# Issue of the x loads in the output phase: residual tiles moved to the Activation queue, and the lead of the layer-norm row loads

A Trainium2 kernel in raw Bass for eight cores, reviewed for correctness before it was run.

## The reference

~~~python
import numpy as np
import jax
import jax.numpy as jnp
def _softmax(x, axis=-1):
    return jax.nn.softmax(x, axis=axis)
def _gelu(x):
    return jax.nn.gelu(x, approximate=True)
def _silu(x):
    return jax.nn.silu(x)
def _sigmoid(x):
    return jax.nn.sigmoid(x)
def _layernorm(x, axis=-1, eps=1e-5):
    m = jnp.mean(x, axis=axis, keepdims=True)
    v = jnp.var(x, axis=axis, keepdims=True)
    return (x - m) / jnp.sqrt(v + eps)
def _scatter_add(tgt, idx, src, axis=0):
    return tgt.at[idx].add(src)
def _segment_sum(src, seg, n):
    return jax.ops.segment_sum(src, seg, n)
kernel_name = 'mk_recurrent_d1_jaxref_2048_8c30a0'
def setup_inputs(seed: int = 0):
    np.random.seed(seed)
    _w = jnp.asarray
    def _L0_attn_setup():
        import jax, jax.numpy as jnp
        import numpy as np
        B, S, H, D = (2, 4096, 16, 128)
        HID = H * D
        C = 128
        EPS = 1e-06
        key = jax.random.key(seed)
        ks = jax.random.split(key, 9)
        sc = 0.02
        w = lambda k: jax.random.normal(k, (HID, HID), jnp.float32) * sc
        return {'x': jax.random.normal(ks[0], (B, S, HID), jnp.float32), 'Wq': w(ks[1]), 'bq': jnp.zeros((HID,), jnp.float32), 'Wk': w(ks[2]), 'bk': jnp.zeros((HID,), jnp.float32), 'Wv': w(ks[3]), 'bv': jnp.zeros((HID,), jnp.float32), 'Wo': w(ks[4]), 'bo': jnp.zeros((HID,), jnp.float32)}
    _L0_attn_in = _L0_attn_setup()
    def _L0_ffn_setup():
        import jax, jax.numpy as jnp
        import numpy as np
        EPS = 1e-05
        key = jax.random.key(seed)
        k1, k2 = jax.random.split(key)
        B, S, D_IN, D_OUT = (8, 2048, 2048, 2048)
        x = jax.random.normal(k1, (B, S, D_IN), dtype=jnp.float32)
        W = jax.random.normal(k2, (D_IN, D_OUT), dtype=jnp.float32)
        ln_w = jnp.ones((D_IN,), dtype=jnp.float32)
        ln_b = jnp.zeros((D_IN,), dtype=jnp.float32)
        return {'x': x, 'W': W, 'ln_w': ln_w, 'ln_b': ln_b}
    _L0_ffn_in = _L0_ffn_setup()
    _d = {
        "L0_attn_x": _L0_attn_in["x"],
        "L0_attn_Wq": _L0_attn_in["Wq"],
        "L0_attn_bq": _L0_attn_in["bq"],
        "L0_attn_Wk": _L0_attn_in["Wk"],
        "L0_attn_bk": _L0_attn_in["bk"],
        "L0_attn_Wv": _L0_attn_in["Wv"],
        "L0_attn_bv": _L0_attn_in["bv"],
        "L0_attn_Wo": _L0_attn_in["Wo"],
        "L0_attn_bo": _L0_attn_in["bo"],
        "L0_ffn_W": _L0_ffn_in["W"],
        "L0_ffn_ln_w": _L0_ffn_in["ln_w"],
        "L0_ffn_ln_b": _L0_ffn_in["ln_b"],
    }
    _x0 = _d["L0_attn_x"]
    _d["L0_attn_x"] = jax.random.normal(jax.random.fold_in(jax.random.key(seed), 1), (8, 4096, 2048), dtype=_x0.dtype)
    del _x0
    return _d
def reference(L0_attn_x, L0_attn_Wq, L0_attn_bq, L0_attn_Wk, L0_attn_bk, L0_attn_Wv, L0_attn_bv, L0_attn_Wo, L0_attn_bo, L0_ffn_W, L0_ffn_ln_w, L0_ffn_ln_b):
    def _L0_attn_ref(x, Wq, bq, Wk, bk, Wv, bv, Wo, bo):
        import jax, jax.numpy as jnp
        import numpy as np
        B, S, H, D = (2, 4096, 16, 128)
        HID = H * D
        C = 128
        EPS = 1e-06
        Bx, Sx, hid = x.shape
        NC = Sx // C
        q = (x @ Wq + bq).reshape(Bx, Sx, H, D)
        k = (x @ Wk + bk).reshape(Bx, Sx, H, D)
        v = (x @ Wv + bv).reshape(Bx, Sx, H, D)
        qf = jax.nn.elu(q) + 1.0
        kf = jax.nn.elu(k) + 1.0
        qf = qf.reshape(Bx, NC, C, H, D)
        kf = kf.reshape(Bx, NC, C, H, D)
        vc = v.reshape(Bx, NC, C, H, D)
        kv = jnp.einsum('bnchd,bnche->bnhde', kf, vc)
        kv_ex = jnp.cumsum(kv, axis=1) - kv
        ksum = kf.sum(axis=2)
        ksum_ex = jnp.cumsum(ksum, axis=1) - ksum
        inter = jnp.einsum('bnchd,bnhde->bnche', qf, kv_ex)
        z_inter = jnp.einsum('bnchd,bnhd->bnch', qf, ksum_ex)
        A = jnp.einsum('bnchd,bnkhd->bnhck', qf, kf)
        causal = jnp.tril(jnp.ones((C, C), dtype=bool))
        A = jnp.where(causal[None, None, None], A, 0.0)
        intra = jnp.einsum('bnhck,bnkhe->bnche', A, vc)
        z_intra = jnp.swapaxes(A.sum(-1), 2, 3)
        out = (inter + intra) / (z_inter + z_intra + EPS)[..., None]
        out = out.reshape(Bx, Sx, hid)
        return out @ Wo + bo
    def _L0_ffn_ref(x, W, ln_w, ln_b):
        import jax, jax.numpy as jnp
        import numpy as np
        EPS = 1e-05
        mean = jnp.mean(x, axis=-1, keepdims=True)
        var = jnp.mean(jnp.square(x - mean), axis=-1, keepdims=True)
        xn = (x - mean) * jax.lax.rsqrt(var + EPS) * ln_w + ln_b
        scale = jnp.mean(jnp.abs(W))
        Wq = jnp.clip(jnp.round(W / scale), -1.0, 1.0)
        Wq = jax.lax.stop_gradient(Wq - W) + W
        return jnp.einsum('bsi,io->bso', xn, Wq)
    x = L0_attn_x
    xn = _layernorm(x, axis=-1)
    s = _L0_attn_ref(xn, L0_attn_Wq, L0_attn_bq, L0_attn_Wk, L0_attn_bk, L0_attn_Wv, L0_attn_bv, L0_attn_Wo, L0_attn_bo)
    g = _silu(_L0_ffn_ref(xn, L0_ffn_W, L0_ffn_ln_w, L0_ffn_ln_b))
    x = x + s * g
    return x
~~~

## The kernel before

This version passed the check below.

Parts that the change does not touch are left out, as marked.

~~~python
import numpy as np
import ml_dtypes
from contextlib import ExitStack
import concourse.bass as bass
import concourse.mybir as mybir
from concourse.bass_utils import run_bass_kernel_spmd
F32 = mybir.dt.float32
BF16 = mybir.dt.bfloat16
AF = mybir.ActivationFunctionType
ALU = mybir.AluOpType
AX = mybir.AxisListType.X
S = 4096
D = 2048
H = 16
T = 1024
NP = S // T
NT = D // 128
MT = T // 128
EPS_LN = 1e-5
EPS_AT = 1e-6
N_CORES = 8
NG = 160
QK0 = 32
FO0 = 96
NCHUNK = 20
LAST_SLOT = 68
NB = 3
VP = 258
VM = H // 2 * VP
HC = 129
SCALE_SLOT = 18
def tern_slot(hb):
    return 21 + 2 * hb
TERN_AT = {tern_slot(hb): hb for hb in range(32)}
C_AT = {tern_slot(8 * n + 7) + 2: n for n in range(4)}
B_AT = {tern_slot(8 * n + 7) + 3: n for n in range(4)}
def abs_step(a):
    return 16 + 2 * a if a < 8 else QK0 + 2 * (a - 8) + 1
ABS_AT = {abs_step(a): a for a in range(16)}
def ln_step(p, m):
    return 122 + 4 * m if p == 0 else 108 + 6 * m
LN_AT = [{ln_step(p, m): (p + 1) * MT + m for m in range(MT)} if p + 1 < NP else {}
         for p in range(NP)]
def of_fo(i):
    n, m = divmod(i - FO0, 16)
    return n, m % 8, m >= 8
def turn_of_banks():
# ... lines 48 to 58 left out
TURN = turn_of_banks()
PLACE = {what: k for k, what in enumerate(TURN)}
# ... lines 61 to 64 left out
def slot_units(t):
    hh, r = divmod(t, 4)
    def head(h, s):
        return (h, s) if 0 <= h < H else None
    if r == 0:
        return head(hh - 2, 1), head(hh - 1, 0), None
# ... lines 71 to 75 left out
def build_nc():
    nc = bass.Bass("TRN2", target_bir_lowering=False, dynamic_dma_scratch_size=8192)
    x_in = nc.dram_tensor("x", [S, D], F32, kind="ExternalInput")
    y_out = nc.dram_tensor("y", [S, D], F32, kind="ExternalOutput")
    wv_in = nc.dram_tensor("w_v", [4, 128, 8192], F32, kind="ExternalInput")
    wqk_in = nc.dram_tensor("w_qk", [8, 128, 8192], F32, kind="ExternalInput")
    wo_in = nc.dram_tensor("w_o", [4, 128, 8192], F32, kind="ExternalInput")
    wf_in = nc.dram_tensor("w_f", [4, 128, 8192], F32, kind="ExternalInput")
    bq_in = nc.dram_tensor("b_q", [128, NT], F32, kind="ExternalInput")
    bk_in = nc.dram_tensor("b_k", [128, NT], F32, kind="ExternalInput")
    bv_in = nc.dram_tensor("b_v", [128, D], F32, kind="ExternalInput")
    bo_in = nc.dram_tensor("b_o", [128, D], F32, kind="ExternalInput")
    lnw_in = nc.dram_tensor("lnw", [128, NT], F32, kind="ExternalInput")
    lnb_in = nc.dram_tensor("lnb", [128, NT], F32, kind="ExternalInput")
    identb_in = nc.dram_tensor("identb", [128, 128], BF16, kind="ExternalInput")
    maskb_in = nc.dram_tensor("maskb", [128, 128], BF16, kind="ExternalInput")
    wscf = nc.dram_tensor("wscf", [4, 128, 8192], BF16, kind="Internal")
    with ExitStack() as ctx:
        e_ = ctx.enter_context
        def sb(name, shape, dt, cx=None):
            return (cx or ctx).enter_context(nc.sbuf_tensor(name, shape, dt))
# ... lines 97 to 100 left out
        brow = [sb(f"brow{i}", [128, 512], F32) for i in range(2)]
        xy = [sb(f"xy{i}", [128, 512], F32) for i in range(4)]
        identb = sb("identb_s", [128, 128], BF16)
        maskb = sb("maskb_s", [128, 128], BF16)
# ... lines 105 to 148 left out
        pj = [e_(nc.psum_tensor(f"pj{i}", [128, 512], F32)) for i in range(NB)]
        px = [e_(nc.psum_tensor(f"px{i}", [128, 512], F32)) for i in range(2)]
        pa = e_(nc.psum_tensor("pa", [128, 512], F32))
        po = e_(nc.psum_tensor("po", [128, 512], F32))
        pz = e_(nc.psum_tensor("pz", [128, 512], F32))
        pxt = [t.ap().bitcast(BF16) for t in px]
        ptr = pxt + [t.ap().bitcast(BF16) for t in (pa, po)]
        def sem(name):
            return e_(nc.semaphore(name))
# ... lines 158 to 161 left out
        s_xt = [sem(f"xt{i}") for i in range(2)]
        s_xr = [sem(f"xr{i}") for i in range(4)]
        s_ys = [sem(f"ys{i}") for i in range(4)]
        s_br = [sem(f"br{i}") for i in range(2)]
        s_kt = [sem(f"kt{i}") for i in range(4)]
# ... lines 167 to 193 left out
        s_vev = sem("vev")
        s_fev = sem("fev")
        s_oev = sem("oev")
        s_yd = sem("yd")
        s_am = sem("am")
        s_ch = sem("ch")
        s_st = sem("st")
        s_nrm = sem("nrm")
        s_bn = sem("bn")
        s_xn = sem("xn")
        s_ter = sem("ter")
        s_wsum = sem("wsum")
        s_thr = sem("thr")
        INI_ALL = 5 * 16
        def xbuf(p):
            return big[(2 * p) % 3]
        def vbuf(p):
            return big[(2 * p + 1) % 3]
        def outs(p, h, s):
            return bass.AP(vbuf(p), s * 4 * VM + h * 128,
                           [[MT * VM, 128], [VM, 4], [1, 128]])
        def kv_out(u, j):
            if j < 3:
                return px[u % 2][:, j * HC:(j + 1) * HC]
            return pz[:, u % 2 * HC:(u % 2 + 1) * HC]
        def o_out(j):
            if j < 3:
                return po[:, j * HC:(j + 1) * HC]
            return pz[:, 2 * HC:3 * HC]
        def blocks(ap):
            return ap.rearrange("p (j c) -> p j c", c=128)
        block = e_(nc.Block())
        @block.sync
        def _(sync):
            def load_first(m):
                if m >= 4:
                    sync.wait_ge(s_xn, m - 3)
                sync.dma_start(out=xfirst[m % 4][:, :],
                               in_=x_in[m * 128:(m + 1) * 128, :]
                               ).then_inc(s_x[m % 4], 16)
            def load_x(g):
                if g % MT == 0:
                    sync.wait_ge(s_nrm, g // MT * 32)
                    for b in range(4):
                        sync.wait_ge(s_ot[b], 16 * 8 * (g // MT))
                sync.wait_ge(s_xn, g - 1)
                sync.dma_start(out=xln[g % 2][:, :],
                               in_=x_in[g * 128:(g + 1) * 128, :]
                               ).then_inc(s_x[g % 2], 16)
            def transpose_x(g):
                p, m = divmod(g, MT)
                if m == 0:
                    sync.wait_ge(s_mm, (p - 1) * NG)
                sync.wait_ge(s_xn, g + 1)
                sync.dma_start_transpose(
                    out=xbuf(p)[:, 0:NT * T].rearrange(
                        "p (i t) -> p i t", t=T)[:, :, m * 128:(m + 1) * 128],
                    in_=xn[g % 2][:, :]).then_inc(s_xt[g % 2], 16)
            def load_bias(p, e):
                k = p * 8 + e
                if 2 <= e < 6:
                    sync.wait_ge(s_vev, p * 32 + (e - 1) * 8)
                elif e >= 6:
                    sync.wait_ge(s_oev, p * 32 + (e - 5) * 8)
                elif p > 0:
                    sync.wait_ge(s_oev, (p - 1) * 32 + (e + 3) * 8)
                src = (bv_in, bo_in)[e // 4]
                n = e % 4
                sync.dma_start(
                    out=brow[k % 2][:, :],
                    in_=src[:, n * 512:(n + 1) * 512]
                    ).then_inc(s_br[k % 2], 16)
            def transpose_k(u, p, h, s):
                sync.wait_ge(s_kq, p * 64 + h * 4 + 2 + s + 1)
                if u >= 4:
                    sync.wait_ge(s_kv, u - 3)
                sync.dma_start_transpose(out=blocks(ktok[u % 4][:, :]),
                                         in_=kh[h % 2][:, s * 512:(s + 1) * 512]
                                         ).then_inc(s_kt[u % 4], 16)
            def transpose_out(u, p, h, s):
                sync.wait_ge(s_nrm, u + 1)
                sync.dma_start_transpose(out=outs(p, h, s), in_=otok[u % 4][:, :]
                                         ).then_inc(s_ot[u % 4], 16)
            def load_piece(k):
                n, q = divmod(k % 16, 4)
                if k < 2:
                    sync.wait_ge(s_xn, MT)
                elif k < 18:
                    sync.wait_ge(s_abs, k - 1)
                else:
                    sync.wait_ge(s_wst[k % 2], 16 * ((k - 16) // 2))
                sync.dma_start(out=stg[k % 2][:, :],
                               in_=wf_in[n, :, q * D:(q + 1) * D]
                               ).then_inc(s_stg[k % 2], 16)
            def store_piece(b):
                n, q = divmod(b, 4)
                sync.wait_ge(s_wp, 2 * b + 2)
                sync.dma_start(out=wscf[n, :, q * D:(q + 1) * D],
                               in_=wpr[b % 2][:, 0:D]
                               ).then_inc(s_wst[b % 2], 16)
            def load_xr(p, n, m):
                k = (p * 4 + n) * 8 + m
                if k >= 4:
                    sync.wait_ge(s_ys[k % 4], 16 * (k // 4))
                g = p * MT + m
                sync.dma_start(out=xy[k % 4][:, :],
                               in_=x_in[g * 128:(g + 1) * 128, n * 512:(n + 1) * 512]
                               ).then_inc(s_xr[k % 4], 16)
            def ternary(i):
                t = i - QK0
                if i == 13:
                    sync.wait_ge(s_mm, 12)
                    load_piece(0)
                    load_piece(1)
                if i - 1 in ABS_AT:
                    load_piece(ABS_AT[i - 1] + 2)
                if t - 1 in TERN_AT and TERN_AT[t - 1] % 2 == 1:
                    store_piece(TERN_AT[t - 1] // 2)
                if t - 2 in TERN_AT and TERN_AT[t - 2] % 2 == 1:
                    b = TERN_AT[t - 2] // 2
                    if b < 14:
                        load_piece(b + 18)
            load_first(0)
            load_first(1)
            load_bias(0, 0)
            sync.wait_ge(s_w[0][1], 16)
            load_first(2)
            sync.wait_ge(s_w[0][2], 16)
            load_first(3)
            load_bias(0, 1)
            for m in range(4, MT):
                load_first(m)
            for p in range(NP):
                for i in range(NG):
                    if QK0 <= i <= QK0 + LAST_SLOT:
                        t = i - QK0
                        z = slot_units(t)[0]
                        if z:
                            transpose_out(unit(p, *z), p, *z)
                        if i < FO0 and t % 4 >= 2:
                            transpose_k(unit(p, t // 4, t % 2), p, t // 4, t % 2)
                    if p == 0:
                        ternary(i)
                    if i in (8, 16, 24, 32):
                        load_bias(p, i // 8 + 1)
                    if i < FO0:
                        continue
                    n, m, o = of_fo(i)
                    if not o and m < 4:
                        load_xr(p, n, m)
                    if o and 2 <= m < 6:
                        load_xr(p, n, m + 2)
                    if i + 5 in LN_AT[p]:
                        load_x(LN_AT[p][i + 5])
                    if i - 2 in LN_AT[p] and p > 0:
                        transpose_x(LN_AT[p][i - 2])
                    if o and m == 7:
                        if n < 2:
                            load_bias(p, 6 + n)
                        elif p + 1 < NP:
                            load_bias(p + 1, n - 2)
        @block.gpsimd
        def _(gpsimd):
            def load_chunk(c):
                p, ci = divmod(c, NCHUNK)
                sl = c % 3
                if c >= 3:
                    gpsimd.wait_ge(s_mm, 8 * (c - 2))
                if ci < 4:
                    src = wv_in[ci, :, :]
                elif ci < 12:
                    src = wqk_in[ci - 4, :, :]
                elif ci % 2 == 0:
                    n = (ci - 12) // 2
                    src = wscf[n, :, :]
                    if p == 0:
                        gpsimd.wait_ge(s_wst[0], 16 * (2 * n + 2))
                        gpsimd.wait_ge(s_wst[1], 16 * (2 * n + 2))
                else:
                    src = wo_in[(ci - 12) // 2, :, :]
                for j in range(4):
                    gpsimd.dma_start(out=ring[sl][:, j * D:(j + 1) * D],
                                     in_=src[:, j * D:(j + 1) * D]
                                     ).then_inc(s_w[sl][j], 16)
            def store_y(k):
                pn, m = divmod(k, 8)
                p, n = divmod(pn, 4)
                g = p * MT + m
                gpsimd.wait_ge(s_yd, k + 1)
                gpsimd.dma_start(
                    out=y_out[g * 128:(g + 1) * 128, n * 512:(n + 1) * 512],
                    in_=xy[k % 4][:, :]).then_inc(s_ys[k % 4], 16)
            load_chunk(0)
            gpsimd.wait_ge(s_xn, 5)
            load_chunk(1)
            gpsimd.wait_ge(s_mm, 6)
            load_chunk(2)
            for p in range(NP):
                for i in range(NG):
                    c = p * NCHUNK + (i + 1) // 8 + 2
                    if i % 8 == 7 and c < NP * NCHUNK:
                        load_chunk(c)
                    k = p * NG + i - 1
                    if k > FO0 and (k % NG == NG - 1 or i - 1 >= FO0):
                        n, m, o = of_fo(k % NG)
                        if o:
                            store_y((k // NG * 4 + n) * 8 + m)
            store_y(NP * 32 - 1)
            for i in range(4):
                gpsimd.wait_ge(s_ys[i], 16 * (NP * 32 // 4))
        @block.scalar
        def _(scalar):
            chain = 0
            def chained(i):
                nonlocal chain
                chain += 1
                i.then_inc(s_aseq, 1)
                scalar.wait_ge(s_aseq, chain)
            def ln_rs(g):
                i = g % 2
                p, m = divmod(g, MT)
                r2c = (p % 2) * MT + m
                scalar.wait_ge(s_bn, g + 1)
                chained(scalar.activation(lst[i][:, 0:1], mv[i][:, 1:2], AF.Ln,
                                          bias=eps_ln[:, :]))
                scalar.activation(lst[i][:, 1:2], lst[i][:, 0:1], AF.Exp, scale=-0.5
                                  ).then_inc(s_r, 1)
                chained(scalar.activation(lst[i][:, 2:3], lst[i][:, 0:1], AF.Exp,
                                          scale=-1.0))
                chained(scalar.activation(lst[i][:, 3:4], mv[i][:, 1:2], AF.Ln,
                                          bias=eps_ln[:, :], scale=lst[i][:, 2:3]))
                scalar.activation(r2[:, r2c:r2c + 1], lst[i][:, 3:4], AF.Exp,
                                  scale=-0.5).then_inc(s_r2, 1)
            def evict_qk(p, t):
                h, r = divmod(t, 4)
                j = p * 64 + t
                b = (bq, bk)[r // 2]
                scalar.wait_ge(s_mm, p * NG + QK0 + t + 1)
                bank = pj[PLACE["g", p * NG + QK0 + t] % NB]
                if j >= 2:
                    scalar.wait_ge(s_kq, j - 1)
                if p > 0 and t < 2:
                    scalar.wait_ge(s_yd, p * 32)
                scalar.activation(ee[j % 2][:, :], bank[:, :], AF.Exp,
                                  bias=b[:, h:h + 1])
                scalar.activation(er[j % 2][:, :], bank[:, :], AF.Relu,
                                  bias=b[:, h:h + 1]).then_inc(s_evq, 1)
            def state_first(u, h):
                if u % 2 == 1:
                    scalar.wait_ge(s_st, u)
                elif u >= 32:
                    scalar.wait_ge(s_st, u - 30)
                if u >= 2:
                    scalar.wait_ge(s_out, u - 1)
                scalar.copy(kvb[u % 2][:, 0:HC], state[:, h * HC:(h + 1) * HC]
                            ).then_inc(s_s0, 1)
            def state_rest(u):
                scalar.wait_ge(s_ch, u + 1)
                scalar.copy(kvb[u % 2][:, HC:4 * HC], ch[:, :]).then_inc(s_s13, 1)
            def attention(p, t):
                _, a, kv = slot_units(t)
                if a:
                    state_first(unit(p, *a), a[0])
                if kv:
                    state_rest(unit(p, *kv))
            def silu(p, n, m):
                j = (p * 4 + n) * 8 + m
                scalar.wait_ge(s_fev, j + 1)
                if j >= 8:
                    scalar.wait_ge(s_yd, j - 7)
                scalar.activation(sg[m][:, :], tf[j % 2][:, :], AF.Silu
                                  ).then_inc(s_silu, 1)
            def abs_piece(a):
                scalar.wait_ge(s_stg[a % 2], 16 * (a // 2 + 1))
                scalar.activation(stg[a % 2][:, :], stg[a % 2][:, :], AF.Abs,
                                  accum_out=wstat[:, a:a + 1]).then_inc(s_abs, 1)
            def weigh_piece(hb):
                b = hb // 2
                scalar.wait_ge(s_ter, hb + 1)
                for i in range(2):
                    c0 = (hb % 2) * 1024 + i * 512
                    k = (2 * hb + i) % 16
                    last = scalar.activation(
                        wpr[b % 2][:, c0:c0 + 512],
                        tern[b % 4][:, c0:c0 + 512], AF.Copy, scale=lnw[:, k:k + 1])
                last.then_inc(s_wp, 1)
            def ternary(i):
                t = i - QK0
                if i in ABS_AT:
                    abs_piece(ABS_AT[i])
                if t - 1 in TERN_AT:
                    weigh_piece(TERN_AT[t - 1])
                if t in C_AT:
                    n = C_AT[t]
                    scalar.wait_ge(s_cmm, n + 1)
                    if n > 0:
                        scalar.wait_ge(s_bmm, n)
                    scalar.copy(c3[0:3, :], pj[PLACE["c", n] % NB][0:3, :]
                                ).then_inc(s_c3, 1)
                if t in B_AT:
                    n = B_AT[t]
                    scalar.wait_ge(s_bmm, n + 1)
                    scalar.copy(c_b[:, n * 512:(n + 1) * 512],
                                pj[PLACE["b", n] % NB][:, :]).then_inc(s_cb, 1)
            def copy_x(m):
                p = m // MT
                for half in range(2):
                    scalar.wait_ge(s_tr, 2 * m + half + 1)
                    last = scalar.copy(
                        xbuf(p)[:, 0:NT * T].rearrange("p (i t) -> p i t", t=T)[
                            :, half * 8:half * 8 + 8,
                            m % MT * 128:(m % MT + 1) * 128],
                        blocks(ptr[(2 * m + half) % 4][:, :]))
                last.then_inc(s_xc, 1)
            scalar.dma_start(out=identb[:, :], in_=identb_in[:, :]).then_inc(s_id, 16)
            scalar.dma_start(out=maskb[:, :], in_=maskb_in[:, :]).then_inc(s_ini, 16)
            scalar.dma_start(out=bq[:, :], in_=bq_in[:, :]).then_inc(s_ini, 16)
            scalar.dma_start(out=bk[:, :], in_=bk_in[:, :]).then_inc(s_ini, 16)
            scalar.dma_start(out=lnw[:, :], in_=lnw_in[:, :]).then_inc(s_ini, 16)
            scalar.dma_start(out=lnb[:, :], in_=lnb_in[:, :]).then_inc(s_ini, 16)
            scalar.wait_ge(s_vini, 1)
            scalar.activation(first_ln[:, :], eps_ln[:, :], AF.Ln)
            ln_rs(0)
            for m in range(MT):
                copy_x(m)
                if m <= 2:
                    ln_rs(m + 1)
                if 2 <= m < MT - 2:
                    ln_rs(m + 2)
            scalar.wait_ge(s_ini, INI_ALL)
            for p in range(NP):
                for i in range(NG):
                    t = i - QK0
                    if QK0 <= i < FO0:
                        evict_qk(p, t)
                    if 0 <= t <= LAST_SLOT:
                        attention(p, t)
                    if i >= FO0:
                        n, m, o = of_fo(i)
                        if not o:
                            silu(p, n, m)
                    if p == 0:
                        ternary(i)
                    if i in LN_AT[p]:
                        ln_rs(LN_AT[p][i])
                    if i - 3 in LN_AT[p] and p == 0:
                        copy_x(LN_AT[p][i - 3])
        @block.vector
        def _(vector):
            chain = 0
            def chained(i):
                nonlocal chain
                chain += 1
                i.then_inc(s_vseq, 1)
                vector.wait_ge(s_vseq, chain)
            def ln_stats(g):
                i = g % 2
                if g < MT:
                    xs = xfirst[g % 4]
                    vector.wait_ge(s_x[g % 4], 16 * (g // 4 + 1))
                else:
                    xs = xln[i]
                    vector.wait_ge(s_x[i], 16 * (2 + (g - MT) // 2 + 1))
                for j in range(4):
                    last = vector.bn_stats(bst[i][:, j * 6:(j + 1) * 6],
                                           xs[:, j * 512:(j + 1) * 512])
                chained(last)
                if g >= 2:
                    vector.wait_ge(s_r2, g - 1)
                vector.bn_aggr(mv[i][:, :], bst[i][:, :]).then_inc(s_bn, 1)
            def ln_apply(g):
                i = g % 2
                xs = xfirst[g % 4] if g < MT else xln[i]
                vector.wait_ge(s_r, g + 1)
                if g == MT:
                    vector.wait_ge(s_cb, 4)
                if 2 <= g < 2 * MT + 2:
                    vector.wait_ge(s_tr, 2 * (g - 1))
                elif g >= 2 * MT + 2:
                    vector.wait_ge(s_xt[i], 16 * ((g - 2 * MT) // 2))
                vector.tensor_scalar(xn[i][:, :], xs[:, :], mv[i][:, 0:1],
                                     lst[i][:, 1:2], ALU.subtract, ALU.mult
                                     ).then_inc(s_xn, 1)
            def evict_v(p, n, m):
                k = p * 8 + n
                vector.wait_ge(s_mm, p * NG + n * 8 + m + 1)
                if m == 0:
                    vector.wait_ge(s_br[k % 2], 16 * (k // 2 + 1))
                dst = bass.AP(vbuf(p), m * VM + n * 2 * VP,
                              [[MT * VM, 128], [VP, 2], [130, 2], [1, 128]])
                def heads(ap):
                    return ap.rearrange("p (a b c) -> p a b c", b=2, c=128)
                vector.tensor_tensor(dst, heads(pj[PLACE["g", p * NG + n * 8 + m] % NB][:, :]),
                                     heads(brow[k % 2][:, :]), ALU.add).then_inc(s_vev, 1)
            def ones_v(p):
                vector.wait_ge(s_mm, p * NG + 1)
                vector.memset(bass.AP(vbuf(p), 128,
                                      [[MT * VM, 128], [VM, MT], [VP, H // 2], [1, 2]]), 1.0)
            def finish_qk(p, t):
                h, r = divmod(t, 4)
                s = r % 2
                u = unit(p, h, s)
                j = p * 64 + t
                dst = (qh, kh)[r // 2][h % 2]
                vector.wait_ge(s_evq, j + 1)
                if u >= 4:
                    vector.wait_ge(s_out if r < 2 else s_kv, u - 3)
                vector.scalar_tensor_tensor(
                    dst[:, s * 512:(s + 1) * 512], ee[j % 2][:, :], 1.0,
                    er[j % 2][:, :], ALU.min, ALU.add).then_inc(s_kq, 1)
            def mask(u):
                vector.wait_ge(s_a, u + 1)
                if u >= 2:
                    vector.wait_ge(s_out, u - 1)
                vector.tensor_tensor(
                    blocks(am[u % 2][:, :]), blocks(pa[:, :]),
                    maskb[:, :].unsqueeze(1).broadcast_to([128, 4, 128]),
                    ALU.mult).then_inc(s_am, 1)
            def states(u, h):
                st = state[:, h * HC:(h + 1) * HC]
                vector.wait_ge(s_kv, u + 1)
                if u > 0:
                    vector.wait_ge(s_s13, u)
                    vector.wait_ge(s_st, u)
                chained(vector.tensor_tensor(ch[:, 0:HC], st, kv_out(u, 0), ALU.add))
                chained(vector.tensor_tensor(ch[:, HC:2 * HC], ch[:, 0:HC],
                                             kv_out(u, 1), ALU.add))
                vector.tensor_tensor(ch[:, 2 * HC:3 * HC], ch[:, HC:2 * HC],
                                     kv_out(u, 2), ALU.add).then_inc(s_ch, 1)
                vector.wait_ge(s_ch, u + 1)
                vector.wait_ge(s_s0, u + 1)
                vector.tensor_tensor(st, ch[:, 2 * HC:3 * HC], kv_out(u, 3), ALU.add
                                     ).then_inc(s_st, 1)
            def normalise(u, h):
                zc, vc = (128, 0) if h % 2 == 0 else (0, 1)
                first = po[:, 0:3 * HC].rearrange("p (j c) -> p j c", c=HC)
                z, r = zi[0], zi[1]
                vector.wait_ge(s_out, u + 1)
                vector.tensor_scalar(z[:, 0:3], first[:, :, zc], EPS_AT, None, ALU.add)
                chained(vector.tensor_scalar(z[:, 3:4], o_out(3)[:, zc:zc + 1], EPS_AT,
                                             None, ALU.add))
                chained(vector.reciprocal(r[:, :], z[:, :]))
                if u >= 4:
                    vector.wait_ge(s_ot[u % 4], 16 * (u // 4))
                vector.tensor_tensor(
                    blocks(otok[u % 4][:, 0:384]), first[:, :, vc:vc + 128],
                    r[:, 0:3].unsqueeze(2).broadcast_to([128, 3, 128]), ALU.mult)
                vector.tensor_scalar(otok[u % 4][:, 384:512], o_out(3)[:, vc:vc + 128],
# ... lines 642 to 684 left out
            def evict_f(p, n, m):
                j = (p * 4 + n) * 8 + m
                i = FO0 + n * 16 + m
                vector.wait_ge(s_mm, p * NG + i + 1)
                if j >= 2:
                    vector.wait_ge(s_silu, j - 1)
                if p == 0 and m == 0:
                    vector.wait_ge(s_cb, n + 1)
                if n == 0 and m == 0:
                    vector.wait_ge(s_r2, (p + 1) * MT)
                r2c = (p % 2) * MT + m
# ... lines 696 to 699 left out
            def evict_o(p, n, m):
                j = (p * 4 + n) * 8 + m
                i = FO0 + n * 16 + 8 + m
                k = p * 8 + 4 + n
                vector.wait_ge(s_mm, p * NG + i + 1)
# ... lines 705 to 713 left out
                chained(vector.tensor_tensor(to[j % 2][:, :], to[j % 2][:, :],
                                             sg[m][:, :], ALU.mult))
                vector.wait_ge(s_xr[j % 4], 16 * (j // 4 + 1))
                vector.tensor_tensor(xy[j % 4][:, :], to[j % 2][:, :], xy[j % 4][:, :],
                                     ALU.add).then_inc(s_yd, 1)
            vector.memset(eps_ln[:, :], EPS_LN)
# ... lines 720 to 729 left out
            for p in range(NP):
                for i in range(NG):
                    t = i - QK0
                    if p == 0 and i + 4 < MT:
                        ln_stats(i + 4)
                    if p == 0 and i + 3 < MT:
                        ln_apply(i + 3)
                    if p == 0 and i == QK0:
                        vector.wait_ge(s_ini, INI_ALL)
                        split_lnb()
# ... lines 740 to 743 left out
                    if 0 <= t <= LAST_SLOT:
                        attention(p, t)
                    if QK0 <= i < FO0:
                        finish_qk(p, t)
                    if i >= FO0:
                        n, m, o = of_fo(i)
                        if o:
                            evict_o(p, n, m)
                        else:
                            evict_f(p, n, m)
                    if p == 0:
# ... lines 755 to 758 left out
                        if t in TERN_AT:
                            ternary(TERN_AT[t])
                    if i in LN_AT[p]:
                        ln_stats(LN_AT[p][i])
                    if i - 1 in LN_AT[p]:
                        ln_apply(LN_AT[p][i - 1])
        @block.tensor
        def _(tensor):
            def take_bank(what):
                k = PLACE[what]
                if k >= NB:
# ... lines 770 to 774 left out
                    elif kind == "b":
                        tensor.wait_ge(s_cb, n + 1)
                    else:
                        p, i = divmod(n, NG)
                        if i < QK0:
                            tensor.wait_ge(s_vev, p * 32 + i + 1)
                        elif i < FO0:
                            tensor.wait_ge(s_evq, p * 64 + i - QK0 + 1)
                        elif (i - FO0) % 16 < 8:
                            tensor.wait_ge(
                                s_fev, p * 32 + (i - FO0) // 16 * 8 + i % 8 + 1)
                        else:
                            tensor.wait_ge(
                                s_oev, p * 32 + (i - FO0) // 16 * 8 + i % 8 + 1)
                return pj[k % NB]
            def wait_chunk(c, j):
                tensor.wait_ge(s_w[c % 3][j], 16 * (c // 3 + 1))
            def rows(p, i, c, src, m):
                bank = take_bank(("g", p * NG + i))
                for k in range(NT):
                    if p == 0 and i + 1 < MT and k == (8 if i == 0 else 4):
                        transpose_x(i + 1)
                    if i % 8 == 0 and k % 4 == 0:
                        wait_chunk(c, k // 4)
                    last = tensor.matmul(
# ... lines 800 to 802 left out
            def columns(p, h, r, c):
# ... lines 804 to 807 left out
                for k in range(NT):
                    if h % 2 == 0 and r % 2 == 0 and k % 8 == 0:
                        wait_chunk(c, r + k // 8)
                    last = tensor.matmul(
# ... lines 812 to 902 left out
            for p in range(NP):
# ... lines 904 to 909 left out
                for i in range(NG):
                    t = i - QK0
                    c = p * NCHUNK + i // 8
                    if i < MT:
                        if p == 0:
                            tensor.wait_ge(s_xc, i + 1)
                        elif p == 1:
                            tensor.wait_ge(s_xc, MT + i + 1)
                        else:
                            g = (p - 2) * MT + i
                            tensor.wait_ge(s_xt[g % 2], 16 * (g // 2 + 1))
                    if i == QK0 + 4:
                        tensor.wait_ge(s_vev, (p + 1) * 32)
                    if i == FO0 + 8:
                        tensor.wait_ge(s_ot[0], 16 * 8 * (p + 1))
                        tensor.wait_ge(s_ot[2], 16 * 8 * (p + 1))
                    if i == FO0 + 12:
                        tensor.wait_ge(s_ot[1], 16 * 8 * (p + 1))
                        tensor.wait_ge(s_ot[3], 16 * 8 * (p + 1))
                    if i < QK0:
                        rows(p, i, c, xtile, i % 8)
                    elif i < FO0:
                        columns(p, t // 4, t % 4, c)
                    elif of_fo(i)[2]:
                        rows(p, i, c, otile, i % 8)
                    else:
                        rows(p, i, c, xtile, i % 8)
                    if 0 <= t <= LAST_SLOT:
                        attention(p, t)
                    if p == 0:
                        ternary(t)
                        if i - 3 in LN_AT[p]:
                            transpose_x(LN_AT[p][i - 3])
    return nc
_NC_CACHE = {}
def _get_nc():
    if "nc" not in _NC_CACHE:
        _NC_CACHE["nc"] = build_nc()
    return _NC_CACHE["nc"]
def kernel(L0_attn_x, L0_attn_Wq, L0_attn_bq, L0_attn_Wk, L0_attn_bk,
# ... lines 950 to 960 left out
    def row(v):
        return np.ascontiguousarray(np.tile(
# ... lines 963 to 987 left out
~~~

## The change

The change takes the loads of the residual x tiles off the SP queue, where they sat between transposes and bias loads, and issues them from the Activation queue at the same steps with the same semaphores. With that queue lighter, the rows of x for the next pass's layer norm are requested ten steps ahead instead of five in every pass after the first. The aim is that neither `xy` nor `xln` arrives late and that waits on finished stores no longer hold up the transposes.

~~~diff
--- before.py
+++ after.py
@@ -290,16 +290,8 @@
                 sync.wait_ge(s_wp, 2 * b + 2)
                 sync.dma_start(out=wscf[n, :, q * D:(q + 1) * D],
                                in_=wpr[b % 2][:, 0:D]
                                ).then_inc(s_wst[b % 2], 16)
-            def load_xr(p, n, m):
-                k = (p * 4 + n) * 8 + m
-                if k >= 4:
-                    sync.wait_ge(s_ys[k % 4], 16 * (k // 4))
-                g = p * MT + m
-                sync.dma_start(out=xy[k % 4][:, :],
-                               in_=x_in[g * 128:(g + 1) * 128, n * 512:(n + 1) * 512]
-                               ).then_inc(s_xr[k % 4], 16)
             def ternary(i):
                 t = i - QK0
                 if i == 13:
                     sync.wait_ge(s_mm, 12)
@@ -338,14 +330,11 @@
                         load_bias(p, i // 8 + 1)
                     if i < FO0:
                         continue
                     n, m, o = of_fo(i)
-                    if not o and m < 4:
-                        load_xr(p, n, m)
-                    if o and 2 <= m < 6:
-                        load_xr(p, n, m + 2)
-                    if i + 5 in LN_AT[p]:
-                        load_x(LN_AT[p][i + 5])
+                    ahead = 5 if p == 0 else 10
+                    if i + ahead in LN_AT[p]:
+                        load_x(LN_AT[p][i + ahead])
                     if i - 2 in LN_AT[p] and p > 0:
                         transpose_x(LN_AT[p][i - 2])
                     if o and m == 7:
                         if n < 2:
@@ -494,8 +483,16 @@
                     n = B_AT[t]
                     scalar.wait_ge(s_bmm, n + 1)
                     scalar.copy(c_b[:, n * 512:(n + 1) * 512],
                                 pj[PLACE["b", n] % NB][:, :]).then_inc(s_cb, 1)
+            def load_xr(p, n, m):
+                k = (p * 4 + n) * 8 + m
+                if k >= 4:
+                    scalar.wait_ge(s_ys[k % 4], 16 * (k // 4))
+                g = p * MT + m
+                scalar.dma_start(out=xy[k % 4][:, :],
+                               in_=x_in[g * 128:(g + 1) * 128, n * 512:(n + 1) * 512]
+                               ).then_inc(s_xr[k % 4], 16)
             def copy_x(m):
                 p = m // MT
                 for half in range(2):
                     scalar.wait_ge(s_tr, 2 * m + half + 1)
@@ -537,8 +534,13 @@
                     if i in LN_AT[p]:
                         ln_rs(LN_AT[p][i])
                     if i - 3 in LN_AT[p] and p == 0:
                         copy_x(LN_AT[p][i - 3])
+                    if i >= FO0:
+                        if not o and m < 4:
+                            load_xr(p, n, m)
+                        if o and 2 <= m < 6:
+                            load_xr(p, n, m + 2)
         @block.vector
         def _(vector):
             chain = 0
             def chained(i):
~~~

## The check

The check is the build for the chip, then a run in the instruction-level simulator with its race detector on. The run must end, and the outputs must be finite and agree with the reference within bounds. The ways it can end:

A. it passes
B. a data race: two accesses to the same memory (SBUF, PSUM or DRAM) that nothing orders, a PSUM bank conflict among them
C. a semaphore race: a wait that different increments can meet, or an increment or clear that is not ordered with a wait and can change what the wait sees
D. deadlock or hang: instructions wait on each other for ever, whether the build finds the cycle, the simulator stops, or the run times out
E. NaN or inf turns up in an output or on the way
F. wrong values: finite, but they differ from the reference by more than the check allows
G. a read of memory that was never written or still holds another tile's data, or an access out of bounds
H. the build refuses the kernel: no space, an operand or instruction that the hardware rules do not allow, or a check of the builder such as low-precision accumulation
I. the chip stops the program with an error

## The review, before the run

**Residual loads, now on ACT**
- Buffer and counts: `load_xr` still waits `s_ys[k % 4]` for `16 * (k // 4)` before it overwrites `xy[k % 4]`. The vector engine still waits `s_xr[j % 4]` for `16 * (j // 4 + 1)`. Store k+4 needs load k+4, which needs store k, so each slot's semaphores have one DMA in flight. No race here.
- Names: `n, m, o` are set earlier in the same iteration under `if i >= FO0`. Each tile is loaded once: m 0..3 on the non-`o` steps, m 4..7 on the `o` steps.
- New blocking of ACT: at an `o` step m it waits for the store of m-2. That store needs `evict_o` two steps back and a store issued one step back, and of ACT's own work these rest only on earlier steps. At m < 4 of the next n it waits for stores of the previous n.
- `load_chunk` on gpsimd at i%8==7 waits only for matmul group i. In pass 0 the `wscf` stores it needs come from pieces ACT has already weighed: n=2, issued at i=111, needs hb 23, which ACT weighs at i=100. No cycle.
- ACT layer-norm work at step i precedes that step's `load_xr`, so `ln_apply` at i+1 is not held up.
- Ordinary DMAs on ACT beside SP transposes are allowed by the Trainium skill's DMA page, "DMA: Bandwidth & Descriptors".

**Layer-norm loads, lead 10 for p > 0**
- Range: `ln_step` gives 108 + 6m, so loads fall at i = 98, 104, ..., 140. All lie past `if i < FO0: continue`, so none is dropped.
- Slot reuse: `sync.wait_ge(s_xn, g - 1)` still covers `xln[g % 2]`. The load for m+1 sits two steps after LN(m-1), and the `ln_apply` it needs is at LN(m-1)+1. Safe.
- First load of a pass (m = 0): this deserves the least trust. `load_x` has a guard for `g % MT == 0`: `sync.wait_ge(s_nrm, g // MT * 32)`, then for all four b `sync.wait_ge(s_ot[b], 16 * 8 * (g // MT))`. It demands that every `transpose_out` of the current pass has landed.
- Those transposes are issued by this same SP stream, at steps `QK0 <= i <= QK0 + LAST_SLOT`, that is up to i = 32 + 68 = 100.
- At t = 68, `slot_units` has hh = 17 and r = 0, so its first entry is `head(15, 1)`. The last unit's transpose is therefore issued at i = 100.

**With numbers, p = 1**
- At i = 98, `98 + 10 = 108` is in `LN_AT[1]`, so SP calls `load_x(16)`. It waits for `s_nrm >= 64` and each `s_ot[b] >= 256`.
- Reading `unit` as 32p + 2h + s, which fits the count of 32 units per pass, unit 63 adds to `s_ot[3]`.
- Before i = 100, `s_ot[3]` has had 8 transposes in pass 0 and at most 7 in pass 1: 15 * 16 = 240.
- The missing 16 come from `transpose_out(63)`, two iterations further down the blocked SP program. No other engine increments `s_ot`.
- The vector engine can reach `s_nrm = 64` without help, since `normalise(63)` needs only `s_ot[3] >= 240`. SP then stands on 256 for ever.
- TensorE stops by `i == FO0 + 12`, where it also waits for `s_ot[3]` at 256. The other engines starve behind it.

With the old lead of 5 this load sat at i = 103, after i = 100. Pass 0 keeps lead 5 (first load at i = 117), so it runs through. The hang comes in pass 1, before any output check.

**Other areas**
Shapes, dtypes, allocations and arithmetic are unchanged. Nothing new is read before it is written.

Chances: A 2%, B 1%, C 1%, D 94%, E 0.3%, F 0.5%, G 0.6%, H 0.4%, I 0.2%.
Forecast: D

## The result

The version deadlocked.

~~~text
DeadlockException: Deadlock detected!
simulate(): machine quiescent with 5 timeline(s) still parked — deadlock:
  core 0 I-1213: parked on SemWait { wait: SyncWait { sync_type: semaphore, id: 169, ant_name: Some("yd"), wait_mode: sem_ge_imm, wait_value: Some(37), wait_reg: None }, receive_overhead_ns: 8 }
  core 0 I-17210: parked on SemWait { wait: SyncWait { sync_type: semaphore, id: 137, ant_name: Some("ot3"), wait_mode: sem_ge_imm, wait_value: Some(256), wait_reg: None }, receive_overhead_ns: 12 }
  core 0 I-2985: parked on SemWait { wait: SyncWait { sync_type: semaphore, id: 174, ant_name: Some("bn"), wait_mode: sem_ge_imm, wait_value: Some(17), wait_reg: None }, receive_overhead_ns: 4 }
  core 0 I-522: parked on SemWait { wait: SyncWait { sync_type: semaphore, id: 137, ant_name: Some("ot3"), wait_mode: sem_ge_imm, wait_value: Some(256), wait_reg: None }, receive_overhead_ns: 0 }
  core 0 I-7242: parked on SemWait { wait: SyncWait { sync_type: semaphore, id: 142, ant_name: Some("mm"), wait_mode: sem_ge_imm, wait_value: Some(269), wait_reg: None }, receive_overhead_ns: 11 }
  Core 0: SP waits for an instruction of its own.
  Core 0: SP is stuck at I-522 (EventSemaphore, just before kernel.py:240): ot3 (Sem137) is 240 and must be >= 256. SP I-526 (DmaTransposeAnt, kernel.py:275) would add 16, but comes 4 instructions after this wait, on the same engine; 16 more instructions would add to it.
  Core 0: PL is stuck at I-1213 (EventSemaphore, just before kernel.py:372): yd (Sem169) is 36 and must be >= 37. DVE I-7250 (TensorTensor, kernel.py:719) would add 1, but comes 8 instructions after I-7242, where DVE is stuck; 91 more instructions would add to it.
  Core 0: DVE is stuck at I-7242 (EventSemaphore, just before kernel.py:711): mm (Sem142) is 268 and must be >= 269. PE I-17227 (Matmult, kernel.py:801) would add 1, but comes 17 instructions after I-17210, where PE is stuck; 371 more instructions would add to it.
  Core 0: PE is stuck at I-17210 (EventSemaphore, just before kernel.py:801): ot3 (Sem137) is 240 and must be >= 256. SP I-526 (DmaTransposeAnt, kernel.py:275) would add 16, but comes 4 instructions after I-522, where SP is stuck; 16 more instructions would add to it.
  Core 0: ACT is stuck at I-2985 (EventSemaphore, just before kernel.py:406): bn (Sem174) is 16 and must be >= 17. DVE I-7258 (BNStatsAggregate, kernel.py:565) would add 1, but comes 16 instructions after I-7242, where DVE is stuck; 15 more instructions would add to it.
~~~

## The repair

A later version passed the same check. Against the failing version:

~~~diff
--- before.py
+++ after.py
@@ -35,18 +35,22 @@
 C_AT = {tern_slot(8 * n + 7) + 2: n for n in range(4)}
 B_AT = {tern_slot(8 * n + 7) + 3: n for n in range(4)}
 def abs_step(a):
     return 16 + 2 * a if a < 8 else QK0 + 2 * (a - 8) + 1
 ABS_AT = {abs_step(a): a for a in range(16)}
 def ln_step(p, m):
     return 122 + 4 * m if p == 0 else 108 + 6 * m
 LN_AT = [{ln_step(p, m): (p + 1) * MT + m for m in range(MT)} if p + 1 < NP else {}
          for p in range(NP)]
+def x_step(p, m):
+    return ln_step(p, m) - (5 if p == 0 else 6 if m == 0 else 10)
+X_AT = [{x_step(p, m): (p + 1) * MT + m for m in range(MT)} if p + 1 < NP else {}
+        for p in range(NP)]
 def of_fo(i):
     n, m = divmod(i - FO0, 16)
     return n, m % 8, m >= 8
 def turn_of_banks():
     turn = []
     for g in range(NP * NG):
         turn.append(("g", g))
         t = g - QK0
         if t == SCALE_SLOT:
@@ -325,21 +329,20 @@
                         if i < FO0 and t % 4 >= 2:
                             transpose_k(unit(p, t // 4, t % 2), p, t // 4, t % 2)
                     if p == 0:
                         ternary(i)
                     if i in (8, 16, 24, 32):
                         load_bias(p, i // 8 + 1)
                     if i < FO0:
                         continue
                     n, m, o = of_fo(i)
-                    ahead = 5 if p == 0 else 10
-                    if i + ahead in LN_AT[p]:
-                        load_x(LN_AT[p][i + ahead])
+                    if i in X_AT[p]:
+                        load_x(X_AT[p][i])
                     if i - 2 in LN_AT[p] and p > 0:
                         transpose_x(LN_AT[p][i - 2])
                     if o and m == 7:
                         if n < 2:
                             load_bias(p, 6 + n)
                         elif p + 1 < NP:
                             load_bias(p + 1, n - 2)
         @block.gpsimd
         def _(gpsimd):
~~~

## Which parts matter

Each of these was run through the same check:

- only the part of the repair at lines 44 to 44 (from `def of_fo(i):`) of the failing version: deadlocked, as before

## Why

**The line.** The fault is the lead given to the first row load of a pass:

`ahead = 5 if p == 0 else 10`
`if i + ahead in LN_AT[p]:`

For p > 0, `ln_step` returns `108 + 6 * m`. With a lead of 10 the load for m = 0 is issued at i = 98; with the old lead of 5 it was issued at i = 103.

That load carries a guard no other row load of the pass has. For p = 1 it is `load_x(16)`, so `g % MT == 0` holds. SP then waits for `s_nrm` at 2 * 32 = 64 and for each `s_ot[b]` at 16 * 8 * 2 = 256.

**Code order on SP.** The waiter is the guard at i = 98. The holder is the last `transpose_out` of the pass, at i = `QK0 + LAST_SLOT` = 100. There t = 68, and `slot_units` gives `head(15, 1)`. The waiter therefore comes first, and in the printed code only SP adds to `s_ot`. SP waits for its own later instruction.

**The tool's numbers.** SP is at I-522 with ot3 at 240, which is 15 transposes of 16. The missing one is SP's I-526, four instructions later. The code between them fits: the `s_xn` wait, the load of row tile 16, the `s_nrm` wait of `transpose_out`, then the transpose. SP had already passed the `s_nrm` wait and the first three `s_ot` waits. The "16 more instructions" are the eight transposes on ot3 in each of passes 2 and 3.

**The other engines follow.**
- PE finishes group 107 of pass 1 (mm = 160 + 108 = 268), then waits for ot3 at 256, printed under `i == FO0 + 12`.
- DVE waits for mm 269, which is `evict_o(1, 0, 4)`.
- PL waits for yd 37, which that same `evict_o` would give.
- ACT waits in `ln_rs(16)` for bn 17, which DVE adds after that `evict_o`.

**The repair.** `x_step` gives m = 0 a lead of 6, so the load falls at i = 102, after the transpose at i = 100. The guard is unchanged and can now be met, so this cures the order rather than silencing the check. The cure takes both halves: the table `X_AT`, and the SP loop that reads it (`if i in X_AT[p]:`). The table alone was run and deadlocked as before, since nothing used it. The loop lines alone were not run.

The lead of 10 for m ≥ 1 stays, at i = 104, 110, ..., 140. So do the lead of 5 in pass 0 and `load_xr` on the Activation queue. The repaired version passes with all three, so none of them is the fault.

By code order a lead of 8 for m = 0 would also do, because `transpose_out` stands before the row load within the step i = 100, while a lead of 9 would still hang (neither run).

**Not settled.** The allocations are left out, so it is not shown which memory the guard protects. Whether dropping the guard would be safe was not run.

## On a chip

Yes, by the code: the semaphore wait comes before every instruction that could still satisfy it, all in SP's one instruction stream, so on a chip the kernel would stop in pass 1 and end in an execute timeout. The Trainium skill's page "Debugging Trainium Hangs" names unsatisfiable semaphore waits as a usual cause of hangs; no chip run is shown.

## The review in hindsight

The review forecast D and was right. The deciding step was to compare two step numbers on the same queue: the guarded load at i = 98 and the last `transpose_out` at i = 100. It then counted `s_ot[3]` to 240 against 256, and the tool printed both numbers.

Its reading of `unit` as 32p + 2h + s rested on a function left out of the listing, and it marked this as a reading that fits the count of units. The report bears out what mattered, since the late transpose adds to ot3. It also placed the stop of TensorE at `i == FO0 + 12` and the hang in pass 1, both confirmed. Its clearance of the moved `load_xr` holds too, because the repaired version keeps that move and passes. No real flaw is visible.

## What to carry to other kernels

When a load is issued earlier in an engine's program, list every wait inside it, including those that apply only to its first trip, and find the instruction that satisfies each. If that instruction is on the same engine, it must stand before the load's new place in program order. A longer lead can suit seven of eight trips and hang on the one that carries an extra guard. In a report with several parked engines, begin with the one that waits for an instruction of its own.
